# A change to a kernel

A Trainium2 kernel in raw Bass. Each change is traced through the code before it is run; then its result is given, and at the end why.

## The inputs

The reference program's inputs, by name, type and shape:

~~~text
dense_ctx: float32 [512, 16]
ids: int32 [512, 39]
tbl_0: float32 [12500, 16]
tbl_1: float32 [1000, 16]
tbl_2: float32 [125000, 16]
tbl_3: float32 [12500, 16]
tbl_4: float32 [1250, 16]
tbl_5: float32 [1250, 16]
tbl_6: float32 [1250, 16]
tbl_7: float32 [12500, 16]
tbl_8: float32 [12500, 16]
tbl_9: float32 [125000, 16]
tbl_10: float32 [125000, 16]
tbl_11: float32 [1250, 16]
tbl_12: float32 [125000, 16]
tbl_13: float32 [125000, 16]
tbl_14: float32 [125000, 16]
tbl_15: float32 [1000, 16]
tbl_16: float32 [1000, 16]
tbl_17: float32 [1250, 16]
tbl_18: float32 [1000, 16]
tbl_19: float32 [1250, 16]
tbl_20: float32 [1250, 16]
tbl_21: float32 [1250, 16]
tbl_22: float32 [12500, 16]
tbl_23: float32 [12500, 16]
tbl_24: float32 [1000, 16]
tbl_25: float32 [1000, 16]
tbl_26: float32 [12500, 16]
tbl_27: float32 [125000, 16]
tbl_28: float32 [12500, 16]
tbl_29: float32 [12500, 16]
tbl_30: float32 [125000, 16]
tbl_31: float32 [1000, 16]
tbl_32: float32 [125000, 16]
tbl_33: float32 [1250, 16]
tbl_34: float32 [12500, 16]
tbl_35: float32 [12500, 16]
tbl_36: float32 [125000, 16]
tbl_37: float32 [125000, 16]
tbl_38: float32 [1250, 16]
W_top1: float32 [272, 512]
b_top1: float32 [512]
W_top2: float32 [512, 256]
b_top2: float32 [256]
W_top3: float32 [256, 1]
L0_rec_W0: float32 [1521, 128]
L0_rec_W1: float32 [2496, 128]
L0_rec_W2: float32 [2496, 128]
L0_rec_b0: float32 [128]
L0_rec_b1: float32 [128]
L0_rec_b2: float32 [128]
~~~

## The kernel

This version passes the check below.

~~~python
from contextlib import ExitStack
import concourse.bass as bass
from concourse import mybir
ALU = mybir.AluOpType
ACT = mybir.ActivationFunctionType
AX = mybir.AxisListType
F32 = mybir.dt.float32
F32R = mybir.dt.float32r
I32 = mybir.dt.int32
FIELDS = 39
DIM = 16
BATCH = 512
SIZE = 128
HALF = SIZE // 2
VOCAB = [12500, 1000, 125000, 12500, 1250, 1250, 1250, 12500, 12500, 125000, 125000, 1250, 125000,
         125000, 125000, 1000, 1000, 1250, 1000, 1250, 1250, 1250, 12500, 12500, 1000, 1000, 12500,
         125000, 12500, 12500, 125000, 1000, 125000, 1250, 12500, 12500, 125000, 125000, 1250]
COLS = 512
ROWS = COLS // DIM
CHUNKS = BATCH // ROWS
PER = 128 // ROWS
GATHERS = -(-FIELDS // PER)
LAST = (FIELDS - PER * (GATHERS - 1)) * ROWS
SHIFTS = 3
PAIR_ROWS = FIELDS * SHIFTS
TILES0 = 7
MIRRORED = range(1, 19)
ARRANGED = FIELDS + SHIFTS * TILES0 - 1
TILES = -(-FIELDS // 2)
PIECE = 4
PIECES = TILES // PIECE
RING = 4
MODES1 = "FVFFVFFVFF"
MODES0 = "VFFV"
MODES2 = "FFVFFVFFVF"
GROUPS1 = [(1, j, 2, m) for j, m in zip(range(0, TILES, 2), MODES1)]
GROUPS0 = [(0, j, min(2, TILES0 - j), m) for j, m in zip(range(0, TILES0, 2), MODES0)]
GROUPS2 = [(2, j, 2, m) for j, m in zip(range(0, TILES, 2), MODES2)]
GROUPS = GROUPS1 + GROUPS0 + GROUPS2
N1, N0 = len(GROUPS1), len(GROUPS0)
END1, END0 = N1 - 1, N1 + N0 - 1
LAYER0 = range(N1, N1 + N0)
GROUP_ROWS = {0: PAIR_ROWS, 1: 128, 2: 128}
PROLOGUE, FINAL = 0, CHUNKS
def earlier(g, run=None):
    if run == PROLOGUE:
        return GROUPS[N1:g]
    if run == FINAL and g > END0:
        return GROUPS0 + GROUPS[:N1] + GROUPS[END0 + 1:g]
    return GROUPS0 + GROUPS[:g]
def slot(g, run=None):
    return len(earlier(g, run)) % RING
def split_in(modes, groups=GROUPS):
    return sum(m in modes for *_, m in groups)
assert len(GROUPS) % RING == 0
def build(nc, table, ids, bases, dense, w0, w0_mirror, w1, w2, b0, b1, b2, wt1, bt1, wt2, bt2, wt3, out):
    ctx = ExitStack()
    def sb(name, shape, dt=F32):
        return ctx.enter_context(nc.sbuf_tensor(name, shape, dt))
    def ps(name):
        return ctx.enter_context(nc.psum_tensor(name, [128, COLS], F32))
    def sem(name):
        return ctx.enter_context(nc.semaphore(name))
    with ctx:
        x_scratch = nc.dram_tensor("x_scratch", [CHUNKS, ARRANGED + 1, COLS], F32, kind="Internal")
        ids_sb = sb("ids_sb", [128, CHUNKS * GATHERS], I32)
        bases_sb = sb("bases_sb", [128, GATHERS], I32)
        rows_now = sb("rows_now", [128, GATHERS], I32)
        gathered_x = sb("gathered_x", [128, GATHERS, DIM])
        w_raw = {0: sb("w0_raw", [PAIR_ROWS, TILES0, SIZE]), 1: sb("w1_raw", [128, TILES, SIZE]),
                 2: sb("w2_raw", [128, TILES, SIZE])}
        mirror = sb("mirror", [PAIR_ROWS, TILES0, SIZE])
        split_tiles, split_list = {}, []
        for layer, j, n, m in GROUPS0 + GROUPS1 + GROUPS2:
            if m != "F":
                split_list.append((layer, j, n, len(split_tiles)))
                for t in range(j, j + n):
                    split_tiles[layer, t] = len(split_tiles)
        w_hi = sb("w_hi", [128, len(split_tiles), SIZE], F32R)
        w_lo = sb("w_lo", [128, len(split_tiles), SIZE], F32R)
        bias = {0: sb("bias0", [128, 1]), 1: sb("bias1", [128, 1]), 2: sb("bias2", [128, 1])}
        x_pairs = sb("x_pairs", [128, TILES, COLS])
        x_same = sb("x_same", [PAIR_ROWS, COLS])
        x_shifted = sb("x_shifted", [PAIR_ROWS, TILES0, COLS])
        direct01 = sb("direct01", [128, COLS])
        direct2 = sb("direct2", [128, COLS])
        z = sb("z", [128, RING, 2, COLS])
        z_hi = sb("z_hi", [128, RING, 2, COLS], F32R)
        z_lo = sb("z_lo", [128, RING, 2, COLS], F32R)
        pooled01 = sb("pooled01", [128, BATCH])
        pooled2 = sb("pooled2", [128, BATCH])
        dense_sb = sb("dense_sb", [DIM, BATCH])
        wt1_sb = sb("wt1_sb", [128, 2, 512])
        wt1_dense = sb("wt1_dense", [DIM, 512])
        wt2_sb = sb("wt2_sb", [128, 4, 256])
        wt3_sb = sb("wt3_sb", [128, 2])
        bt1_sb = sb("bt1_sb", [128, 4])
        bt2_sb = sb("bt2_sb", [128, 2])
        top1 = x_pairs[:, 0:4, :]
        top2 = x_pairs[:, 4:6, :]
        y_sb = sb("y_sb", [128, BATCH // 128])
        acc = {0: ps("acc0"), 1: ps("acc1"), 2: ps("acc2")}
        top_acc = [ps("top_acc0"), ps("top_acc1")]
        y_acc = acc[0]
        h1 = ps("h1")
        h2 = ps("h2")
        ids_loaded = sem("ids_loaded")
        x_gathered = sem("x_gathered")
        scratch_written = sem("scratch_written")
        x_same_loaded = sem("x_same_loaded")
        x_shifted_loaded = sem("x_shifted_loaded")
        x_pairs_loaded = [sem(f"x_pairs_loaded{p}") for p in range(PIECES)]
        w_loaded = {n: sem(f"w{n}_loaded") for n in (0, 1, 2)}
        mirror_loaded = sem("mirror_loaded")
        top_loaded = sem("top_loaded")
        w0_summed = sem("w0_summed")
        w_hi_ready = sem("w_hi_ready")
        w_lo_ready = sem("w_lo_ready")
        mirror_cleared = sem("mirror_cleared")
        w_padded = sem("w_padded")
        z_ready = sem("z_ready")
        z_hi_ready = sem("z_hi_ready")
        z_lo_by_vector = sem("z_lo_by_vector")
        z_lo_by_gpsimd = sem("z_lo_by_gpsimd")
        z_used = sem("z_used")
        h1_ready = sem("h1_ready")
        h2_ready = sem("h2_ready")
        direct0_ready = sem("direct0_ready")
        direct1_ready = sem("direct1_ready")
        direct2_ready = sem("direct2_ready")
        pooled01_ready = sem("pooled01_ready")
        pooled2_ready = sem("pooled2_ready")
        top1_acc_ready = sem("top1_acc_ready")
        top1_ready = sem("top1_ready")
        top2_acc_ready = sem("top2_acc_ready")
        top2_ready = sem("top2_ready")
        y_acc_ready = sem("y_acc_ready")
        y_ready = sem("y_ready")
        out_written = sem("out_written")
        def made(i, g, run=None):
            return i * len(GROUPS) + (len(earlier(g, run)) + 1)
        def split_made(i, g, modes, run=None):
            return i * split_in(modes) + split_in(modes, earlier(g, run) + [GROUPS[g]])
        block = ctx.enter_context(nc.Block())
        @block.sync
        def _(sp):
            def write_scratch(c):
                sp.wait_ge(x_gathered, 16 * GATHERS * (c + 1))
                whole = PER * (GATHERS - 1)
                x_c = x_scratch[c, 0:whole, :].rearrange("(g f) (r d) -> (f r) g d", f=PER, d=DIM)
                sp.dma_start(x_c, gathered_x[:, 0:GATHERS - 1, :]).then_inc(scratch_written, 16)
                x_c = x_scratch[c, whole:FIELDS, :].rearrange("f (r d) -> (f r) d", d=DIM)
                sp.dma_start(x_c, gathered_x[0:LAST, GATHERS - 1, :]).then_inc(scratch_written, 16)
                again = (ARRANGED + 1 - FIELDS) // PER
                x_c = x_scratch[c, FIELDS:FIELDS + again * PER, :].rearrange(
                    "(g f) (r d) -> (f r) g d", f=PER, d=DIM)
                sp.dma_start(x_c, gathered_x[:, 0:again, :]).then_inc(scratch_written, 16)
            def load_layer0(c, written):
                sp.wait_ge(scratch_written, written)
                for k in range(SHIFTS):
                    rows = slice(FIELDS * k, FIELDS * (k + 1))
                    sp.dma_start(x_same[rows, :], x_scratch[c, 0:FIELDS, :]).then_inc(x_same_loaded, 16)
                    first = x_scratch[c, k:k + 1, :]
                    src = bass.AP(first.tensor, first.offset,
                                  [[COLS, FIELDS], [SHIFTS * COLS, TILES0], [1, COLS]])
                    sp.dma_start(x_shifted[rows, :, :], src).then_inc(x_shifted_loaded, 16)
            def load_pairs(c, p):
                for i in range(2):
                    first = x_scratch[c, 2 * PIECE * p + i:2 * PIECE * p + i + 1, :]
                    src = bass.AP(first.tensor, first.offset,
                                  [[0, HALF], [2 * COLS, PIECE], [1, COLS]])
                    sp.dma_start(x_pairs[HALF * i:HALF * (i + 1), PIECE * p:PIECE * (p + 1), :], src)\
                        .then_inc(x_pairs_loaded[p], 16)
            sp.dma_start(ids_sb[:, :], ids).then_inc(ids_loaded, 16)
            sp.dma_start(bases_sb[:, :], bases).then_inc(ids_loaded, 16)
            sp.dma_start(w_raw[0][:, :, :], w0).then_inc(w_loaded[0], 16)
            sp.wait_ge(mirror_cleared, 1)
            for k, t0, t1 in ((0, 1, 7), (1, 0, 6), (2, 0, 6)):
                rows = slice(FIELDS * k, FIELDS * (k + 1))
                sp.dma_start(mirror[rows, t0:t1, :], w0_mirror[rows, t0:t1, :])\
                    .then_inc(mirror_loaded, 16)
            for n, w in ((1, w1), (2, w2)):
                whole = FIELDS // 2
                sp.dma_start(w_raw[n][:, 0:whole, :],
                             w[0:128 * whole, :].rearrange("(t p) s -> p t s", p=128)).then_inc(w_loaded[n], 16)
                sp.dma_start(w_raw[n][0:HALF, whole, :], w[128 * whole:, :]).then_inc(w_loaded[n], 16)
            for n, b in ((0, b0), (1, b1), (2, b2)):
                sp.dma_start(bias[n][:, :], b.rearrange("(p a) -> p a", a=1)).then_inc(w_loaded[n], 16)
            write_scratch(0)
            load_layer0(0, 48)
            for p in range(PIECES):
                load_pairs(0, p)
            sp.dma_start(wt1_sb[:, :, :], wt1[0:256, :].rearrange("(t p) n -> p t n", p=128)).then_inc(top_loaded, 16)
            sp.dma_start(wt1_dense[:, :], wt1[256:, :]).then_inc(top_loaded, 16)
            sp.dma_start(wt2_sb[:, :, :], wt2.rearrange("(t p) n -> p t n", p=128)).then_inc(top_loaded, 16)
            sp.dma_start(wt3_sb[:, :], wt3).then_inc(top_loaded, 16)
            sp.dma_start(bt1_sb[:, :], bt1).then_inc(top_loaded, 16)
            sp.dma_start(bt2_sb[:, :], bt2).then_inc(top_loaded, 16)
            sp.dma_start(dense_sb[:, :], dense).then_inc(top_loaded, 16)
            write_scratch(1)
            sp.wait_ge(z_ready, N0)
            load_layer0(1, 96)
            def iteration(i, ahead):
                if ahead:
                    write_scratch(i + 2)
                    written = sp.snap(i * 48 + 48 * 3)
                    sp.wait_ge(z_ready, made(i, END0))
                    load_layer0(i + 2, written)
                for p in range(PIECES):
                    sp.wait_ge(z_ready, made(i, END0 + PIECE // 2 * (p + 1)))
                    load_pairs(i + 1, p)
            with sp.Fori(0, CHUNKS - 2) as i:
                iteration(i, True)
            iteration(CHUNKS - 2, False)
            sp.wait_ge(y_ready, 1)
            sp.dma_start(out.rearrange("(p t) a -> p (t a)", p=128), y_sb[:, :]).then_inc(out_written, 16)
            sp.wait_ge(out_written, 16)
        @block.gpsimd
        def _(pool):
            def gather(c):
                nc.gpsimd.tensor_tensor(rows_now[:, :], ids_sb[:, bass.ds(c * GATHERS, GATHERS)],
                                        bases_sb[:, :], ALU.add)
                pool.drain()
                for g in range(GATHERS):
                    n = 128 if g < GATHERS - 1 else LAST
                    nc.gpsimd.indirect_dma_start(
                        gathered_x[0:n, g, :], None, table,
                        bass.IndirectOffsetOnAxis(ap=rows_now[0:n, g:g + 1], axis=0)).then_inc(x_gathered, 16)
            def lows(i, groups, run=None):
                for g in groups:
                    layer, _, n, m = GROUPS[g]
                    if m == "G":
                        s = slot(g, run)
                        k = GROUP_ROWS[layer]
                        pool.wait_ge(z_hi_ready, split_made(i, g, "VG", run))
                        nc.gpsimd.tensor_tensor(z_lo[0:k, s, 0:n, :], z[0:k, s, 0:n, :],
                                                z_hi[0:k, s, 0:n, :].bitcast(F32), ALU.subtract)\
                            .then_inc(z_lo_by_gpsimd, 1)
            for n in (1, 2):
                nc.gpsimd.memset(w_raw[n][HALF:, TILES - 1, :], 0.0).then_inc(w_padded, 1)
            pool.wait_ge(w_padded, 2)
            pool.wait_ge(ids_loaded, 32)
            gather(0)
            pool.wait_ge(scratch_written, 48)
            gather(1)
            lows(0, LAYER0, PROLOGUE)
            with pool.Fori(0, CHUNKS - 2) as i:
                pool.wait_ge(scratch_written, i * 48 + 96)
                gather(i + 2)
                lows(i, range(len(GROUPS)))
            lows(CHUNKS - 2, range(len(GROUPS)))
            lows(CHUNKS - 1, [g for g in range(len(GROUPS)) if g not in LAYER0], FINAL)
        @block.vector
        def _(dve):
            def product(i, g, run=None):
                layer, j, n, m = GROUPS[g]
                s = slot(g, run)
                k = GROUP_ROWS[layer]
                if not (isinstance(i, int) and made(i, g, run) <= RING):
                    dve.wait_ge(z_used, made(i, g, run) - RING)
                if layer == 0:
                    if j == 0:
                        loads = i * 16 * SHIFTS + 16 * SHIFTS * (1 if run == PROLOGUE else 2)
                        dve.wait_ge(x_same_loaded, loads)
                        dve.wait_ge(x_shifted_loaded, loads)
                    in0, h = x_shifted[:, j:j + n, :], x_same[:, :]
                else:
                    if j % PIECE == 0:
                        dve.wait_ge(x_pairs_loaded[j // PIECE], i * 32 + 32)
                    if j == 0:
                        dve.wait_ge({1: h1_ready, 2: h2_ready}[layer], i * 2 + 2)
                    in0, h = x_pairs[:, j:j + n, :], {1: h1, 2: h2}[layer][:, :]
                nc.vector.tensor_tensor(z[0:k, s, 0:n, :], in0, h.unsqueeze(1).broadcast_to([k, n, COLS]),
                                        ALU.mult).then_inc(z_ready, 1)
            def low(i, g, run=None):
                layer, _, n, m = GROUPS[g]
                if m != "V":
                    return
                s = slot(g, run)
                k = GROUP_ROWS[layer]
                dve.wait_ge(z_hi_ready, split_made(i, g, "VG", run))
                nc.vector.tensor_tensor(z_lo[0:k, s, 0:n, :], z[0:k, s, 0:n, :],
                                        z_hi[0:k, s, 0:n, :].bitcast(F32), ALU.subtract)\
                    .then_inc(z_lo_by_vector, 1)
            def pool01(i):
                dve.wait_ge(direct0_ready, i + 1)
                dve.wait_ge(direct1_ready, i + 1)
                nc.vector.tensor_reduce(pooled01[:, bass.ds(i * ROWS, ROWS)],
                                        direct01[:, :].rearrange("p (r d) -> p r d", d=DIM),
                                        AX.X, ALU.add).then_inc(pooled01_ready, 1)
            def pool2(i):
                dve.wait_ge(direct2_ready, i + 1)
                nc.vector.tensor_reduce(pooled2[:, bass.ds(i * ROWS, ROWS)],
                                        direct2[:, :].rearrange("p (r d) -> p r d", d=DIM),
                                        AX.X, ALU.add).then_inc(pooled2_ready, 1)
            def iteration(i, run=None, first=False):
                todo = [g for g in range(len(GROUPS)) if not (run == FINAL and g in LAYER0)]
                for n, g in enumerate(todo):
                    early = run == FINAL and g == END0 + 1
                    if early:
                        low(i, END1, run)
                    product(i, g, run)
                    if n and not early:
                        low(i, todo[n - 1], run)
                    if g == 4 and not first:
                        pool2(i - 1)
                    if g == END0 + 2:
                        pool01(i)
                low(i, todo[-1], run)
            nc.vector.memset(mirror[:, :, :], 0.0).then_inc(mirror_cleared, 1)
            dve.wait_ge(mirror_loaded, 48)
            dve.wait_ge(w_loaded[0], 32)
            nc.vector.tensor_tensor(w_raw[0][:, :, :], w_raw[0][:, :, :], mirror[:, :, :], ALU.add)\
                .then_inc(w0_summed, 1)
            for n, (layer, t, m, q) in enumerate(split_list):
                k = GROUP_ROWS[layer]
                dve.wait_ge(w_hi_ready, n + 1)
                nc.vector.tensor_tensor(w_lo[0:k, q:q + m, :], w_raw[layer][:, t:t + m, :],
                                        w_hi[0:k, q:q + m, :].bitcast(F32), ALU.subtract).then_inc(w_lo_ready, 1)
            for g in LAYER0:
                product(0, g, PROLOGUE)
                if g > LAYER0[0]:
                    low(0, g - 1, PROLOGUE)
            low(0, END0, PROLOGUE)
            iteration(0, first=True)
            with dve.Fori(1, CHUNKS - 1) as i:
                iteration(i)
            iteration(CHUNKS - 1, FINAL)
            pool2(CHUNKS - 1)
            dve.wait_ge(y_acc_ready, 1)
            nc.vector.tensor_copy(y_sb[:, :], y_acc[:, 0:BATCH // 128]).then_inc(y_ready, 1)
        @block.scalar
        def _(act):
            def high(i, g, run=None):
                layer, _, n, m = GROUPS[g]
                if m == "F":
                    return
                s = slot(g, run)
                k = GROUP_ROWS[layer]
                act.wait_ge(z_ready, made(i, g, run))
                nc.scalar.activation(z_hi[0:k, s, 0:n, :], z[0:k, s, 0:n, :], ACT.Copy)\
                    .then_inc(z_hi_ready, 1)
            def relu(dst, layer, p0, done):
                nc.scalar.activation(dst, acc[layer][p0:p0 + HALF, :], ACT.Relu,
                                     bias=bias[layer][p0:p0 + HALF, :]).then_inc(done, 1)
            def finish0(c):
                act.wait_ge(z_used, made(0, END0, PROLOGUE) if isinstance(c, int) and c == 0 else
                            made(c - 1, END0))
                relu(h1[0:HALF, :], 0, 0, h1_ready)
                relu(h1[HALF:, :], 0, 0, h1_ready)
            def finish0_direct(c, first=False):
                if not first:
                    act.wait_ge(pooled01_ready, c)
                relu(direct01[HALF:, :], 0, HALF, direct0_ready)
            def finish1(c):
                act.wait_ge(z_used, made(c, END1))
                relu(h2[HALF:, :], 1, HALF, h2_ready)
                relu(h2[0:HALF, :], 1, HALF, h2_ready)
                relu(direct01[0:HALF, :], 1, 0, direct1_ready)
            def finish2(c, run=None):
                act.wait_ge(z_used, made(c, len(GROUPS) - 1, run))
                nc.scalar.activation(direct2[:, :], acc[2][:, :], ACT.Relu, bias=bias[2][:, :])\
                    .then_inc(direct2_ready, 1)
            def iteration(i, run=None, first=False):
                for g in range(len(GROUPS)):
                    if run == FINAL and g in LAYER0:
                        continue
                    high(i, g, run)
                    if g == 1 and not first:
                        finish2(i - 1)
                    if g == (END1 if run == FINAL else END1 + 2):
                        finish1(i)
                    if g == END0 + 2 and run != FINAL:
                        finish0(i + 1)
                        finish0_direct(i + 1)
            act.wait_ge(w0_summed, 1)
            for n, (layer, t, m, q) in enumerate(split_list):
                k = GROUP_ROWS[layer]
                if layer and split_list[n - 1][0] != layer:
                    act.wait_ge(w_loaded[layer], 48)
                    act.wait_ge(w_padded, layer)
                nc.scalar.activation(w_hi[0:k, q:q + m, :], w_raw[layer][:, t:t + m, :], ACT.Copy)\
                    .then_inc(w_hi_ready, 1)
            for g in LAYER0:
                high(0, g, PROLOGUE)
            finish0(0)
            finish0_direct(0, first=True)
            iteration(0, first=True)
            with act.Fori(1, CHUNKS - 1) as i:
                iteration(i)
            iteration(CHUNKS - 1, FINAL)
            finish2(CHUNKS - 1, FINAL)
            act.wait_ge(top_loaded, 16 * 7)
            for m in range(4):
                act.wait_ge(top1_acc_ready, m + 1)
                nc.scalar.activation(top1[:, m, :], top_acc[m % 2][:, :], ACT.Relu,
                                     bias=bt1_sb[:, m:m + 1]).then_inc(top1_ready, 1)
            for m in range(2):
                act.wait_ge(top2_acc_ready, m + 1)
                nc.scalar.activation(top2[:, m, :], top_acc[m % 2][:, :], ACT.Relu,
                                     bias=bt2_sb[:, m:m + 1]).then_inc(top2_ready, 1)
        @block.tensor
        def _(pe):
            def group(i, g, run=None):
                layer, j, n, m = GROUPS[g]
                s = slot(g, run)
                k = GROUP_ROWS[layer]
                tiles = TILES if layer else TILES0
                if m == "F":
                    pe.wait_ge(z_ready, made(i, g, run))
                else:
                    lo_ready = {"V": z_lo_by_vector, "G": z_lo_by_gpsimd}[m]
                    pe.wait_ge(lo_ready, split_made(i, g, m, run))
                for t in range(j, j + n):
                    if m == "F":
                        parts = [(w_raw[layer][:, t, :], z)]
                    else:
                        q = split_tiles[layer, t]
                        parts = [(w_lo[0:k, q, :], z_hi), (w_hi[0:k, q, :], z_hi), (w_hi[0:k, q, :], z_lo)]
                    for u, (w, of) in enumerate(parts):
                        last = nc.tensor.matmul(acc[layer][:, :], w, of[0:k, s, t - j, :],
                                                start=(t == 0 and u == 0),
                                                stop=(t == tiles - 1 and u == len(parts) - 1))
                last.then_inc(z_used, 1)
            def iteration(i, run=None):
                for g in range(len(GROUPS)):
                    layer = GROUPS[g][0]
                    if run == FINAL and layer == 0:
                        continue
                    if g == N1:
                        pe.wait_ge(h1_ready, i * 2 + 2)
                        pe.wait_ge(direct0_ready, i + 1)
                    group(i, g, run)
            pe.wait_ge(w0_summed, 1)
            pe.wait_ge(w_lo_ready, sum(layer == 0 for layer, *_ in split_list))
            for g in LAYER0:
                group(0, g, PROLOGUE)
            pe.wait_ge(w_loaded[1], 48)
            pe.wait_ge(w_loaded[2], 48)
            pe.wait_ge(w_padded, 2)
            pe.wait_ge(w_lo_ready, len(split_list))
            with pe.Fori(0, CHUNKS - 1) as i:
                iteration(i)
            iteration(CHUNKS - 1, FINAL)
            pe.wait_ge(top_loaded, 16 * 7)
            pe.wait_ge(pooled01_ready, CHUNKS)
            pe.wait_ge(pooled2_ready, CHUNKS)
            for m in range(4):
                if m >= 2:
                    pe.wait_ge(top1_ready, m - 1)
                at = slice(128 * m, 128 * (m + 1))
                a = top_acc[m % 2][:, :]
                nc.tensor.matmul(a, wt1_sb[:, 0, at], pooled01[:, :], start=True, stop=False)
                nc.tensor.matmul(a, wt1_dense[:, at], dense_sb[:, :], start=False, stop=False)
                nc.tensor.matmul(a, wt1_sb[:, 1, at], pooled2[:, :], start=False, stop=True)\
                    .then_inc(top1_acc_ready, 1)
            pe.wait_ge(top1_ready, 4)
            for m in range(2):
                for t in range(4):
                    last = nc.tensor.matmul(top_acc[m][:, :], wt2_sb[:, t, 128 * m:128 * (m + 1)],
                                            top1[:, t, :], start=(t == 0), stop=(t == 3))
                last.then_inc(top2_acc_ready, 1)
            pe.wait_ge(top2_ready, 2)
            four = BATCH // 128
            for t in range(four):
                for m in range(2):
                    last = nc.tensor.matmul(y_acc[:, t:t + 1], top2[:, m, t::four], wt3_sb[:, m:m + 1],
                                            start=(m == 0), stop=(m == 1))
            last.then_inc(y_acc_ready, 1)
def kernel(**inputs):
    import numpy as np
    import concourse.bacc as bacc
    from concourse import mybir as mb
    from concourse.bass_utils import run_bass_kernel_spmd as run
    a = {k: np.asarray(v) for k, v in inputs.items()}
    table = np.concatenate([a[f"tbl_{f}"] for f in range(FIELDS)])
    starts = np.concatenate([[0], np.cumsum(VOCAB)[:-1]]).astype(np.int32)
    padded = np.zeros((BATCH, GATHERS * PER), a["ids"].dtype)
    padded[:, :FIELDS] = a["ids"]
    ids = padded.reshape(CHUNKS, ROWS, GATHERS, PER).transpose(3, 1, 0, 2).reshape(128, CHUNKS * GATHERS)
    bases = np.zeros(GATHERS * PER, np.int32)
    bases[:FIELDS] = starts
    bases = np.repeat(bases.reshape(GATHERS, PER).T, ROWS, axis=0)
    r = a["L0_rec_W0"].reshape(FIELDS, FIELDS, SIZE)
    f = np.arange(FIELDS)[None, :, None]
    s = SHIFTS * np.arange(TILES0)[None, None, :] + np.arange(SHIFTS)[:, None, None]
    other = (f + s) % FIELDS
    w0 = r[f, other].reshape(PAIR_ROWS, TILES0, SIZE)
    w0_mirror = r[other, f].reshape(PAIR_ROWS, TILES0, SIZE)
    swap = np.r_[HALF:SIZE, 0:HALF]
    wt1 = a["W_top1"][np.r_[HALF:SIZE, 0:HALF, SIZE:272]]
    given = {
        "table": table, "ids": ids, "bases": bases, "dense": a["dense_ctx"].T,
        "w0": w0, "w0_mirror": w0_mirror, "w1": a["L0_rec_W1"][:, swap], "w2": a["L0_rec_W2"],
        "b0": a["L0_rec_b0"], "b1": a["L0_rec_b1"][swap], "b2": a["L0_rec_b2"],
        "wt1": wt1, "bt1": a["b_top1"].reshape(4, 128).T, "wt2": a["W_top2"],
        "bt2": a["b_top2"].reshape(2, 128).T, "wt3": a["W_top3"].reshape(2, 128).T,
    }
    nc = bacc.Bacc("TRN2", target_bir_lowering=False, num_devices=1)
    arrays, aps = {}, {}
    for name, x in given.items():
        x = np.ascontiguousarray(x)
        arrays[name + "_dram"] = x
        aps[name] = nc.dram_tensor(name + "_dram", x.shape, mb.dt.from_np(x.dtype), kind="ExternalInput").ap()
    out = nc.dram_tensor("out_dram", (BATCH, 1), mb.dt.float32, kind="ExternalOutput").ap()
    build(nc, **aps, out=out)
    result = run(nc, [arrays], core_ids=[0])
    return result.results[0]["out_dram"]
~~~

## The check

Each version is built for the chip and then run in the instruction-level simulator with its race detector on. The run must end, and the outputs must be finite and agree with the reference within bounds. A version can fail by a data race, a semaphore race, a deadlock, NaN or inf, wrong values, a read of memory that it has not written, or a refusal by the build. The simulator fills memory that was never written with NaN and refuses most reads of bytes that still belong to an earlier tile.

## Change 1, to the kernel above

~~~diff
--- before.py
+++ after.py
@@ -24,12 +24,15 @@
 SHIFTS = 3
 PAIR_ROWS = FIELDS * SHIFTS
 TILES0 = 7
+PARTS0 = [(0, 2), (2, TILES0)]
 MIRRORED = range(1, 19)
 ARRANGED = FIELDS + SHIFTS * TILES0 - 1
 TILES = -(-FIELDS // 2)
 PIECE = 4
 PIECES = TILES // PIECE
-RING = 4
+GATHER_FROM = 1
+RING = 6
+SPLIT_RING = 4
 MODES1 = "FVFFVFFVFF"
 MODES0 = "VFFV"
 MODES2 = "FFVFFVFFVF"
@@ -52,7 +55,20 @@
     return len(earlier(g, run)) % RING
 def split_in(modes, groups=GROUPS):
     return sum(m in modes for *_, m in groups)
-assert len(GROUPS) % RING == 0
+TOWER_PARTS = [(0, 384), (384, BATCH)]
+def split_slot(g, run=None):
+    return split_in("VG", earlier(g, run)) % SPLIT_RING
+def last_use(i, g, run=None):
+    if run == PROLOGUE:
+        before = [(n + 1, x) for n, x in enumerate(GROUPS[N1:g])]
+    elif isinstance(i, int) and i == 0:
+        before = [(n + 1, x) for n, x in enumerate(GROUPS0 + GROUPS[:g])]
+    else:
+        now = earlier(g, run)[N0:]
+        before = [(n + 1 + N0 - len(GROUPS), x) for n, x in enumerate(GROUPS + now)]
+    before = [n for n, (*_, m) in before if m in "VG"]
+    return before[-SPLIT_RING] if len(before) >= SPLIT_RING else None
+assert len(GROUPS) % RING == 0 and split_in("VG") % SPLIT_RING == 0
 def build(nc, table, ids, bases, dense, w0, w0_mirror, w1, w2, b0, b1, b2, wt1, bt1, wt2, bt2, wt3, out):
     ctx = ExitStack()
     def sb(name, shape, dt=F32):
@@ -81,12 +97,12 @@
         bias = {0: sb("bias0", [128, 1]), 1: sb("bias1", [128, 1]), 2: sb("bias2", [128, 1])}
         x_pairs = sb("x_pairs", [128, TILES, COLS])
         x_same = sb("x_same", [PAIR_ROWS, COLS])
-        x_shifted = sb("x_shifted", [PAIR_ROWS, TILES0, COLS])
+        x_shifted = sb("x_shifted", [128, TILES0, COLS])
         direct01 = sb("direct01", [128, COLS])
         direct2 = sb("direct2", [128, COLS])
         z = sb("z", [128, RING, 2, COLS])
-        z_hi = sb("z_hi", [128, RING, 2, COLS], F32R)
-        z_lo = sb("z_lo", [128, RING, 2, COLS], F32R)
+        z_hi = sb("z_hi", [128, SPLIT_RING, 2, COLS], F32R)
+        z_lo = sb("z_lo", [128, SPLIT_RING, 2, COLS], F32R)
         pooled01 = sb("pooled01", [128, BATCH])
         pooled2 = sb("pooled2", [128, BATCH])
         dense_sb = sb("dense_sb", [DIM, BATCH])
@@ -96,19 +112,19 @@
         wt3_sb = sb("wt3_sb", [128, 2])
         bt1_sb = sb("bt1_sb", [128, 4])
         bt2_sb = sb("bt2_sb", [128, 2])
-        top1 = x_pairs[:, 0:4, :]
-        top2 = x_pairs[:, 4:6, :]
-        y_sb = sb("y_sb", [128, BATCH // 128])
+        top1 = x_shifted[:, 0:4, :]
+        top2 = x_shifted[:, 4:6, :]
+        y_sb = sb("y_sb", [1, BATCH])
         acc = {0: ps("acc0"), 1: ps("acc1"), 2: ps("acc2")}
         top_acc = [ps("top_acc0"), ps("top_acc1")]
-        y_acc = acc[0]
+        y_acc = acc[0][0:1, :]
         h1 = ps("h1")
         h2 = ps("h2")
         ids_loaded = sem("ids_loaded")
         x_gathered = sem("x_gathered")
         scratch_written = sem("scratch_written")
         x_same_loaded = sem("x_same_loaded")
-        x_shifted_loaded = sem("x_shifted_loaded")
+        x_shifted_loaded = [sem(f"x_shifted_loaded{p}") for p in range(len(PARTS0))]
         x_pairs_loaded = [sem(f"x_pairs_loaded{p}") for p in range(PIECES)]
         w_loaded = {n: sem(f"w{n}_loaded") for n in (0, 1, 2)}
         mirror_loaded = sem("mirror_loaded")
@@ -160,10 +176,13 @@
                 for k in range(SHIFTS):
                     rows = slice(FIELDS * k, FIELDS * (k + 1))
                     sp.dma_start(x_same[rows, :], x_scratch[c, 0:FIELDS, :]).then_inc(x_same_loaded, 16)
-                    first = x_scratch[c, k:k + 1, :]
-                    src = bass.AP(first.tensor, first.offset,
-                                  [[COLS, FIELDS], [SHIFTS * COLS, TILES0], [1, COLS]])
-                    sp.dma_start(x_shifted[rows, :, :], src).then_inc(x_shifted_loaded, 16)
+                for part, (t0, t1) in enumerate(PARTS0):
+                    for k in range(SHIFTS):
+                        rows = slice(FIELDS * k, FIELDS * (k + 1))
+                        first = x_scratch[c, SHIFTS * t0 + k:SHIFTS * t0 + k + 1, :]
+                        src = bass.AP(first.tensor, first.offset,
+                                      [[COLS, FIELDS], [SHIFTS * COLS, t1 - t0], [1, COLS]])
+                        sp.dma_start(x_shifted[rows, t0:t1, :], src).then_inc(x_shifted_loaded[part], 16)
             def load_pairs(c, p):
                 for i in range(2):
                     first = x_scratch[c, 2 * PIECE * p + i:2 * PIECE * p + i + 1, :]
@@ -173,83 +192,78 @@
                         .then_inc(x_pairs_loaded[p], 16)
             sp.dma_start(ids_sb[:, :], ids).then_inc(ids_loaded, 16)
             sp.dma_start(bases_sb[:, :], bases).then_inc(ids_loaded, 16)
-            sp.dma_start(w_raw[0][:, :, :], w0).then_inc(w_loaded[0], 16)
-            sp.wait_ge(mirror_cleared, 1)
-            for k, t0, t1 in ((0, 1, 7), (1, 0, 6), (2, 0, 6)):
-                rows = slice(FIELDS * k, FIELDS * (k + 1))
-                sp.dma_start(mirror[rows, t0:t1, :], w0_mirror[rows, t0:t1, :])\
-                    .then_inc(mirror_loaded, 16)
-            for n, w in ((1, w1), (2, w2)):
-                whole = FIELDS // 2
-                sp.dma_start(w_raw[n][:, 0:whole, :],
-                             w[0:128 * whole, :].rearrange("(t p) s -> p t s", p=128)).then_inc(w_loaded[n], 16)
-                sp.dma_start(w_raw[n][0:HALF, whole, :], w[128 * whole:, :]).then_inc(w_loaded[n], 16)
-            for n, b in ((0, b0), (1, b1), (2, b2)):
-                sp.dma_start(bias[n][:, :], b.rearrange("(p a) -> p a", a=1)).then_inc(w_loaded[n], 16)
             write_scratch(0)
             load_layer0(0, 48)
             for p in range(PIECES):
                 load_pairs(0, p)
-            sp.dma_start(wt1_sb[:, :, :], wt1[0:256, :].rearrange("(t p) n -> p t n", p=128)).then_inc(top_loaded, 16)
-            sp.dma_start(wt1_dense[:, :], wt1[256:, :]).then_inc(top_loaded, 16)
-            sp.dma_start(wt2_sb[:, :, :], wt2.rearrange("(t p) n -> p t n", p=128)).then_inc(top_loaded, 16)
-            sp.dma_start(wt3_sb[:, :], wt3).then_inc(top_loaded, 16)
-            sp.dma_start(bt1_sb[:, :], bt1).then_inc(top_loaded, 16)
-            sp.dma_start(bt2_sb[:, :], bt2).then_inc(top_loaded, 16)
-            sp.dma_start(dense_sb[:, :], dense).then_inc(top_loaded, 16)
             write_scratch(1)
             sp.wait_ge(z_ready, N0)
             load_layer0(1, 96)
             def iteration(i, ahead):
-                if ahead:
-                    write_scratch(i + 2)
-                    written = sp.snap(i * 48 + 48 * 3)
-                    sp.wait_ge(z_ready, made(i, END0))
-                    load_layer0(i + 2, written)
                 for p in range(PIECES):
                     sp.wait_ge(z_ready, made(i, END0 + PIECE // 2 * (p + 1)))
                     load_pairs(i + 1, p)
+                if ahead:
+                    write_scratch(i + 2)
+                    load_layer0(i + 2, i * 48 + 48 * 3)
             with sp.Fori(0, CHUNKS - 2) as i:
                 iteration(i, True)
             iteration(CHUNKS - 2, False)
             sp.wait_ge(y_ready, 1)
-            sp.dma_start(out.rearrange("(p t) a -> p (t a)", p=128), y_sb[:, :]).then_inc(out_written, 16)
+            sp.dma_start(out.rearrange("b a -> a b"), y_sb[:, :]).then_inc(out_written, 16)
             sp.wait_ge(out_written, 16)
         @block.gpsimd
         def _(pool):
-            def gather(c):
+            def find_rows(c):
                 nc.gpsimd.tensor_tensor(rows_now[:, :], ids_sb[:, bass.ds(c * GATHERS, GATHERS)],
                                         bases_sb[:, :], ALU.add)
                 pool.drain()
-                for g in range(GATHERS):
-                    n = 128 if g < GATHERS - 1 else LAST
-                    nc.gpsimd.indirect_dma_start(
-                        gathered_x[0:n, g, :], None, table,
-                        bass.IndirectOffsetOnAxis(ap=rows_now[0:n, g:g + 1], axis=0)).then_inc(x_gathered, 16)
-            def lows(i, groups, run=None):
-                for g in groups:
-                    layer, _, n, m = GROUPS[g]
-                    if m == "G":
-                        s = slot(g, run)
-                        k = GROUP_ROWS[layer]
-                        pool.wait_ge(z_hi_ready, split_made(i, g, "VG", run))
-                        nc.gpsimd.tensor_tensor(z_lo[0:k, s, 0:n, :], z[0:k, s, 0:n, :],
-                                                z_hi[0:k, s, 0:n, :].bitcast(F32), ALU.subtract)\
-                            .then_inc(z_lo_by_gpsimd, 1)
+            def gather(g):
+                n = 128 if g < GATHERS - 1 else LAST
+                nc.gpsimd.indirect_dma_start(
+                    gathered_x[0:n, g, :], None, table,
+                    bass.IndirectOffsetOnAxis(ap=rows_now[0:n, g:g + 1], axis=0)).then_inc(x_gathered, 16)
+            def low(i, g, run=None):
+                layer, _, n, _ = GROUPS[g]
+                s, q = slot(g, run), split_slot(g, run)
+                k = GROUP_ROWS[layer]
+                pool.wait_ge(z_hi_ready, split_made(i, g, "VG", run))
+                nc.gpsimd.tensor_tensor(z_lo[0:k, q, 0:n, :], z[0:k, s, 0:n, :],
+                                        z_hi[0:k, q, 0:n, :].bitcast(F32), ALU.subtract)\
+                    .then_inc(z_lo_by_gpsimd, 1)
+            mine = [g for g in range(len(GROUPS)) if GROUPS[g][3] == "G"]
             for n in (1, 2):
                 nc.gpsimd.memset(w_raw[n][HALF:, TILES - 1, :], 0.0).then_inc(w_padded, 1)
             pool.wait_ge(w_padded, 2)
             pool.wait_ge(ids_loaded, 32)
-            gather(0)
+            find_rows(0)
+            for g in range(GATHERS):
+                gather(g)
             pool.wait_ge(scratch_written, 48)
-            gather(1)
-            lows(0, LAYER0, PROLOGUE)
+            find_rows(1)
+            for g in range(GATHERS):
+                gather(g)
+            for g in LAYER0:
+                if g in mine:
+                    low(0, g, PROLOGUE)
             with pool.Fori(0, CHUNKS - 2) as i:
-                pool.wait_ge(scratch_written, i * 48 + 96)
-                gather(i + 2)
-                lows(i, range(len(GROUPS)))
-            lows(CHUNKS - 2, range(len(GROUPS)))
-            lows(CHUNKS - 1, [g for g in range(len(GROUPS)) if g not in LAYER0], FINAL)
+                done = 0
+                for n, g in enumerate(mine or [None]):
+                    if n == GATHER_FROM:
+                        pool.wait_ge(scratch_written, i * 48 + 96)
+                        find_rows(i + 2)
+                    if n >= GATHER_FROM:
+                        upto = -(-GATHERS * (n - GATHER_FROM + 1) // max(1, len(mine) - GATHER_FROM))
+                        for q in range(done, upto):
+                            gather(q)
+                        done = upto
+                    if mine:
+                        low(i, g)
+            for g in mine:
+                low(CHUNKS - 2, g)
+            for g in mine:
+                if g not in LAYER0:
+                    low(CHUNKS - 1, g, FINAL)
         @block.vector
         def _(dve):
             def product(i, g, run=None):
@@ -259,11 +273,13 @@
                 if not (isinstance(i, int) and made(i, g, run) <= RING):
                     dve.wait_ge(z_used, made(i, g, run) - RING)
                 if layer == 0:
+                    loads = i * 16 * SHIFTS + 16 * SHIFTS * (1 if run == PROLOGUE else 2)
                     if j == 0:
-                        loads = i * 16 * SHIFTS + 16 * SHIFTS * (1 if run == PROLOGUE else 2)
                         dve.wait_ge(x_same_loaded, loads)
-                        dve.wait_ge(x_shifted_loaded, loads)
-                    in0, h = x_shifted[:, j:j + n, :], x_same[:, :]
+                    for part, (t0, _) in enumerate(PARTS0):
+                        if j == t0:
+                            dve.wait_ge(x_shifted_loaded[part], loads)
+                    in0, h = x_shifted[0:k, j:j + n, :], x_same[:, :]
                 else:
                     if j % PIECE == 0:
                         dve.wait_ge(x_pairs_loaded[j // PIECE], i * 32 + 32)
@@ -276,11 +292,11 @@
                 layer, _, n, m = GROUPS[g]
                 if m != "V":
                     return
-                s = slot(g, run)
+                s, q = slot(g, run), split_slot(g, run)
                 k = GROUP_ROWS[layer]
                 dve.wait_ge(z_hi_ready, split_made(i, g, "VG", run))
-                nc.vector.tensor_tensor(z_lo[0:k, s, 0:n, :], z[0:k, s, 0:n, :],
-                                        z_hi[0:k, s, 0:n, :].bitcast(F32), ALU.subtract)\
+                nc.vector.tensor_tensor(z_lo[0:k, q, 0:n, :], z[0:k, s, 0:n, :],
+                                        z_hi[0:k, q, 0:n, :].bitcast(F32), ALU.subtract)\
                     .then_inc(z_lo_by_vector, 1)
             def pool01(i):
                 dve.wait_ge(direct0_ready, i + 1)
@@ -327,18 +343,20 @@
                 iteration(i)
             iteration(CHUNKS - 1, FINAL)
             pool2(CHUNKS - 1)
-            dve.wait_ge(y_acc_ready, 1)
-            nc.vector.tensor_copy(y_sb[:, :], y_acc[:, 0:BATCH // 128]).then_inc(y_ready, 1)
+            dve.wait_ge(y_acc_ready, len(TOWER_PARTS))
+            nc.vector.tensor_copy(y_sb[:, :], y_acc).then_inc(y_ready, 1)
         @block.scalar
         def _(act):
             def high(i, g, run=None):
                 layer, _, n, m = GROUPS[g]
                 if m == "F":
                     return
-                s = slot(g, run)
-                k = GROUP_ROWS[layer]
+                s, q = slot(g, run), split_slot(g, run)
+                k = GROUP_ROWS[layer]
+                if last_use(i, g, run) is not None:
+                    act.wait_ge(z_used, i * len(GROUPS) + last_use(i, g, run))
                 act.wait_ge(z_ready, made(i, g, run))
-                nc.scalar.activation(z_hi[0:k, s, 0:n, :], z[0:k, s, 0:n, :], ACT.Copy)\
+                nc.scalar.activation(z_hi[0:k, q, 0:n, :], z[0:k, s, 0:n, :], ACT.Copy)\
                     .then_inc(z_hi_ready, 1)
             def relu(dst, layer, p0, done):
                 nc.scalar.activation(dst, acc[layer][p0:p0 + HALF, :], ACT.Relu,
@@ -361,6 +379,16 @@
                 act.wait_ge(z_used, made(c, len(GROUPS) - 1, run))
                 nc.scalar.activation(direct2[:, :], acc[2][:, :], ACT.Relu, bias=bias[2][:, :])\
                     .then_inc(direct2_ready, 1)
+            def tower_relus(part):
+                b0, b1 = TOWER_PARTS[part]
+                for m in range(4):
+                    act.wait_ge(top1_acc_ready, 4 * part + m + 1)
+                    nc.scalar.activation(top1[:, m, b0:b1], top_acc[m % 2][:, b0:b1], ACT.Relu,
+                                         bias=bt1_sb[:, m:m + 1]).then_inc(top1_ready, 1)
+                for m in range(2):
+                    act.wait_ge(top2_acc_ready, 2 * part + m + 1)
+                    nc.scalar.activation(top2[:, m, b0:b1], top_acc[m % 2][:, b0:b1], ACT.Relu,
+                                         bias=bt2_sb[:, m:m + 1]).then_inc(top2_ready, 1)
             def iteration(i, run=None, first=False):
                 for g in range(len(GROUPS)):
                     if run == FINAL and g in LAYER0:
@@ -370,9 +398,32 @@
                         finish2(i - 1)
                     if g == (END1 if run == FINAL else END1 + 2):
                         finish1(i)
+                        if run == FINAL:
+                            act.wait_ge(top_loaded, 16 * 7)
+                            tower_relus(0)
                     if g == END0 + 2 and run != FINAL:
                         finish0(i + 1)
                         finish0_direct(i + 1)
+            act.dma_start(w_raw[0][:, :, :], w0).then_inc(w_loaded[0], 16)
+            act.wait_ge(mirror_cleared, 1)
+            for k, t0, t1 in ((0, 1, 7), (1, 0, 6), (2, 0, 6)):
+                rows = slice(FIELDS * k, FIELDS * (k + 1))
+                act.dma_start(mirror[rows, t0:t1, :], w0_mirror[rows, t0:t1, :])\
+                    .then_inc(mirror_loaded, 16)
+            for n, b in ((0, b0), (1, b1), (2, b2)):
+                act.dma_start(bias[n][:, :], b.rearrange("(p a) -> p a", a=1)).then_inc(w_loaded[n], 16)
+            for n, w in ((1, w1), (2, w2)):
+                whole = FIELDS // 2
+                act.dma_start(w_raw[n][:, 0:whole, :],
+                              w[0:128 * whole, :].rearrange("(t p) s -> p t s", p=128)).then_inc(w_loaded[n], 16)
+                act.dma_start(w_raw[n][0:HALF, whole, :], w[128 * whole:, :]).then_inc(w_loaded[n], 16)
+            act.dma_start(wt1_sb[:, :, :], wt1[0:256, :].rearrange("(t p) n -> p t n", p=128)).then_inc(top_loaded, 16)
+            act.dma_start(wt1_dense[:, :], wt1[256:, :]).then_inc(top_loaded, 16)
+            act.dma_start(wt2_sb[:, :, :], wt2.rearrange("(t p) n -> p t n", p=128)).then_inc(top_loaded, 16)
+            act.dma_start(wt3_sb[:, :], wt3).then_inc(top_loaded, 16)
+            act.dma_start(bt1_sb[:, :], bt1).then_inc(top_loaded, 16)
+            act.dma_start(bt2_sb[:, :], bt2).then_inc(top_loaded, 16)
+            act.dma_start(dense_sb[:, :], dense).then_inc(top_loaded, 16)
             act.wait_ge(w0_summed, 1)
             for n, (layer, t, m, q) in enumerate(split_list):
                 k = GROUP_ROWS[layer]
@@ -390,15 +441,7 @@
                 iteration(i)
             iteration(CHUNKS - 1, FINAL)
             finish2(CHUNKS - 1, FINAL)
-            act.wait_ge(top_loaded, 16 * 7)
-            for m in range(4):
-                act.wait_ge(top1_acc_ready, m + 1)
-                nc.scalar.activation(top1[:, m, :], top_acc[m % 2][:, :], ACT.Relu,
-                                     bias=bt1_sb[:, m:m + 1]).then_inc(top1_ready, 1)
-            for m in range(2):
-                act.wait_ge(top2_acc_ready, m + 1)
-                nc.scalar.activation(top2[:, m, :], top_acc[m % 2][:, :], ACT.Relu,
-                                     bias=bt2_sb[:, m:m + 1]).then_inc(top2_ready, 1)
+            tower_relus(1)
         @block.tensor
         def _(pe):
             def group(i, g, run=None):
@@ -413,18 +456,48 @@
                     pe.wait_ge(lo_ready, split_made(i, g, m, run))
                 for t in range(j, j + n):
                     if m == "F":
-                        parts = [(w_raw[layer][:, t, :], z)]
+                        parts = [(w_raw[layer][:, t, :], z[0:k, s, t - j, :])]
                     else:
-                        q = split_tiles[layer, t]
-                        parts = [(w_lo[0:k, q, :], z_hi), (w_hi[0:k, q, :], z_hi), (w_hi[0:k, q, :], z_lo)]
+                        q, r = split_tiles[layer, t], split_slot(g, run)
+                        hi, lo = z_hi[0:k, r, t - j, :], z_lo[0:k, r, t - j, :]
+                        parts = [(w_lo[0:k, q, :], hi), (w_hi[0:k, q, :], hi), (w_hi[0:k, q, :], lo)]
                     for u, (w, of) in enumerate(parts):
-                        last = nc.tensor.matmul(acc[layer][:, :], w, of[0:k, s, t - j, :],
+                        last = nc.tensor.matmul(acc[layer][:, :], w, of,
                                                 start=(t == 0 and u == 0),
                                                 stop=(t == tiles - 1 and u == len(parts) - 1))
                 last.then_inc(z_used, 1)
+            def tower(part):
+                b0, b1 = TOWER_PARTS[part]
+                pe.wait_ge(top_loaded, 16 * 7)
+                pe.wait_ge(pooled01_ready, b1 // ROWS)
+                pe.wait_ge(pooled2_ready, b1 // ROWS)
+                for m in range(4):
+                    if m >= 2:
+                        pe.wait_ge(top1_ready, 4 * part + m - 1)
+                    elif part:
+                        pe.wait_ge(top2_ready, 2 * part)
+                    at = slice(128 * m, 128 * (m + 1))
+                    a = top_acc[m % 2][:, b0:b1]
+                    nc.tensor.matmul(a, wt1_sb[:, 0, at], pooled01[:, b0:b1], start=True, stop=False)
+                    nc.tensor.matmul(a, wt1_dense[:, at], dense_sb[:, b0:b1], start=False, stop=False)
+                    nc.tensor.matmul(a, wt1_sb[:, 1, at], pooled2[:, b0:b1], start=False, stop=True)\
+                        .then_inc(top1_acc_ready, 1)
+                pe.wait_ge(top1_ready, 4 * part + 4)
+                for m in range(2):
+                    for t in range(4):
+                        last = nc.tensor.matmul(top_acc[m][:, b0:b1], wt2_sb[:, t, 128 * m:128 * (m + 1)],
+                                                top1[:, t, b0:b1], start=(t == 0), stop=(t == 3))
+                    last.then_inc(top2_acc_ready, 1)
+                for m in range(2):
+                    pe.wait_ge(top2_ready, 2 * part + m + 1)
+                    last = nc.tensor.matmul(y_acc[:, b0:b1], wt3_sb[:, m:m + 1], top2[:, m, b0:b1],
+                                            start=(m == 0), stop=(m == 1))
+                last.then_inc(y_acc_ready, 1)
             def iteration(i, run=None):
                 for g in range(len(GROUPS)):
                     layer = GROUPS[g][0]
+                    if run == FINAL and g == END0 + 1:
+                        tower(0)
                     if run == FINAL and layer == 0:
                         continue
                     if g == N1:
@@ -442,31 +515,7 @@
             with pe.Fori(0, CHUNKS - 1) as i:
                 iteration(i)
             iteration(CHUNKS - 1, FINAL)
-            pe.wait_ge(top_loaded, 16 * 7)
-            pe.wait_ge(pooled01_ready, CHUNKS)
-            pe.wait_ge(pooled2_ready, CHUNKS)
-            for m in range(4):
-                if m >= 2:
-                    pe.wait_ge(top1_ready, m - 1)
-                at = slice(128 * m, 128 * (m + 1))
-                a = top_acc[m % 2][:, :]
-                nc.tensor.matmul(a, wt1_sb[:, 0, at], pooled01[:, :], start=True, stop=False)
-                nc.tensor.matmul(a, wt1_dense[:, at], dense_sb[:, :], start=False, stop=False)
-                nc.tensor.matmul(a, wt1_sb[:, 1, at], pooled2[:, :], start=False, stop=True)\
-                    .then_inc(top1_acc_ready, 1)
-            pe.wait_ge(top1_ready, 4)
-            for m in range(2):
-                for t in range(4):
-                    last = nc.tensor.matmul(top_acc[m][:, :], wt2_sb[:, t, 128 * m:128 * (m + 1)],
-                                            top1[:, t, :], start=(t == 0), stop=(t == 3))
-                last.then_inc(top2_acc_ready, 1)
-            pe.wait_ge(top2_ready, 2)
-            four = BATCH // 128
-            for t in range(four):
-                for m in range(2):
-                    last = nc.tensor.matmul(y_acc[:, t:t + 1], top2[:, m, t::four], wt3_sb[:, m:m + 1],
-                                            start=(m == 0), stop=(m == 1))
-            last.then_inc(y_acc_ready, 1)
+            tower(1)
 def kernel(**inputs):
     import numpy as np
     import concourse.bacc as bacc
~~~

### Trace

1. The diff, hunk by hunk.
 - Constants: `PARTS0`, `GATHER_FROM = 1`, `RING` 4 to 6, `SPLIT_RING = 4`. The three `MODES` strings are untouched.
 - Helpers `TOWER_PARTS`, `split_slot`, `last_use`, and a second condition in the assert.
 - Buffers: `x_shifted` on 128 partitions, `z` with 6 slots, `z_hi`/`z_lo` with 4; `top1`/`top2` alias `x_shifted`; `y_sb` is `[1, 512]`; `y_acc` is row 0 of `acc0`.
 - Semaphores: `x_shifted_loaded` becomes a list of two.
 - sync: weight and tower loads leave; the pair loads come ahead of `write_scratch(i + 2)` and `load_layer0`; the output view changes.
 - gpsimd: `gather` splits into `find_rows` and `gather(g)`; the loop over chunks is rewritten.
 - vector: part waits, `split_slot` in `low`, last copy from `y_acc`.
 - scalar: `last_use` wait, `tower_relus`, weight DMAs at the head.
 - tensor: split operands by `split_slot`, `tower(part)` run for part 0 in the FINAL run before group 14, and for part 1 at the end.

2. Constants. `GROUPS` has 10 + 4 + 10 = 24 entries; 24 % 6 = 0. Split groups sit at indices 1, 4, 7, 10, 13, 16, 19, 22, which is 8; 8 % 4 = 0. Both conditions of the assert hold. `z` grows by 8 KiB per partition and `y_sb` to 2 KiB; the large buffers add up to about 177 KiB against roughly 208 KiB usable.

3. Is a `z` slot overwritten early? The product waits `made(i, g, run) - RING`. For i = 0, g = 2, `made` is 7, so it waits for `z_used` 1, the group that had slot 0. For looped i, g = 0 waits for 24i − 1, which is 23 at i = 1. `z_used` follows the PE's group, which follows the low, which follows the high, so every reader of the slot is covered.

4. Is a `z_hi` slot overwritten early? At i = 0, g = 7, the earlier splits have ordinals 1, 4, 6 and 9; `before[-4]` is 1, the prologue's first group, which had split slot 0. For i ≥ 1, g = 1, the last four are indices 13, 16, 19, 22; the first gives 13 + 1 + 4 − 24 = −6, so the wait is 24i − 6, equal to `made(i - 1, 13)`. `act.wait_ge(z_used, i * len(GROUPS) + last_use(i, g, run))` closes it, and `z_lo` follows through `z_hi_ready`.

5. Layer 0 loads. Part 1 starts at row 3·2 + k; its highest row is 6 + 2 + 38 + 12 = 58, within the 60 scratch rows. Each part gets 3 DMAs of 16 per chunk, which matches `loads`. The products wait at j = 0 and j = 2, and rows 117 to 127 are excluded by `x_shifted[0:k, j:j + n, :]`. The overwrite in `load_layer0(i + 2, ...)` comes after a wait for `made(i, 23)`, later than the last reader, `made(i, 13)`.

6. Scalar head. `w_loaded[0]` gets w0 and b0, 32 in all; `w_loaded[1]` and `[2]` get three DMAs each, 48. `mirror_cleared` comes from the first vector instruction. No circular wait arises here.

7. The gpsimd loop. `mine = [g for g in range(len(GROUPS)) if GROUPS[g][3] == "G"]`. Which groups qualify? `MODES1` is "FVFFVFFVFF", `MODES0` is "VFFV", `MODES2` is "FFVFFVFFVF". No letter is G, so `mine` is empty.
 The loop `for n, g in enumerate(mine or [None])` therefore has one trip, n = 0, g = None. `if n == GATHER_FROM` compares 0 with 1 and is false. `if n >= GATHER_FROM` is false as well. `if mine` is false. The body of `pool.Fori(0, CHUNKS - 2)` issues no `wait_ge`, no `find_rows` and no `gather`.

8. Is there another gather for chunk 2 onward? Before the loop, chunks 0 and 1 are gathered, 10 DMAs each (`GATHERS` = 10), bringing `x_gathered` to 320. After the loop there are only `low` calls over an empty list. Nothing else increments `x_gathered`.
 On sync, `iteration(0, True)` runs the five pair loads and then `write_scratch(2)`, whose first line is `sp.wait_ge(x_gathered, 16 * GATHERS * (c + 1))`, with the value 16 · 10 · 3 = 480. The semaphore stays at 320, so sync stops there in its first trip.

9. What follows downstream. Vector finishes iteration 0: layer 0 of chunk 1 needs `x_same_loaded` 96, which prologue loads supplied. In iteration 1, group 10 needs 48 + 96 = 144, but `load_layer0(2, ...)` is never reached. Vector stops, then scalar at the next `z_ready` or `z_used`, and PE at the next group. The output DMA on sync is behind the stuck wait as well, so the run cannot end.

10. Could something fail before that point? Until then chunks 0 and 1 are handled. `load_pairs(1, p)` reads scratch chunk 1, whose writing was awaited through `load_layer0(1, 96)`. Reloading a piece follows `sp.wait_ge(z_ready, made(i, END0 + PIECE // 2 * (p + 1)))`, which covers the last layer-2 reader of that piece; its layer-1 readers come earlier still. `finish0`, `finish1` and `finish2` keep their waits. The 320 increments and the scratch waits are met only by full counts. No race or unwritten read shows in that stretch.

11. The tower, briefly, though it is never reached. `tower(0)` needs pooled counts of 12, available in the FINAL run. `elif part: pe.wait_ge(top2_ready, 2 * part)` guards reuse of `top_acc`. The y matmul writes partition 0 of `acc0`; the `h1` readers of that half are ordered through the layer-1 product's `h1_ready` wait, and `finish0_direct` reads partitions 64 to 127, another quadrant, which the Trainium skill says does not collide. A second `start` clears written bits of the bank and not the data, so the columns of part 0 stay readable.

12. Weighing. The missing gathers are certain on every schedule: sync waits for 480 while only 320 can ever arrive. An empty loop body on gpsimd leaves a small chance that the builder objects first, and the Trainium skill does not say so. The forecast is a hang in sync's first trip, with the other engines following in the next iteration.

Verdict before the run: it deadlocks (chance of passing: 2 in 100).

### Result

The version deadlocked.

~~~text
DeadlockException: Deadlock detected!
simulate(): machine quiescent with 18 timeline(s) still parked — deadlock:
  The program has branches, so an instruction said to be still to come may never run.
  Core 0: SP is stuck at I-1259 (FusedRegOps, just before kernel.py:167): x_gathered (Sem101) is 320 and must be >= 480. Everything found on this core that adds to it has run; PL I-313 (DMACopy, kernel.py:223) is the last in program order.
  Core 0: PE is stuck at I-999 (Matmult, kernel.py:465): z_lo_by_vector (Sem123) is 13 and must be >= 14. DVE I-467 (TensorTensor, kernel.py:298) adds 1 on each pass of its loop, and DVE is stuck in that loop at 
~~~

## Trying a fix

Steps 7 and 8 found this fault: 320 on `x_gathered` is two chunks of ten gathers, and 480 is sync's demand for chunk 2. The cut message's PE line follows from it. A repair must clamp the starting trip for a `mine` shorter than two.

~~~diff
--- before.py
+++ after.py
@@ -249,10 +249,11 @@
             with pool.Fori(0, CHUNKS - 2) as i:
                 done = 0
+                start = min(GATHER_FROM, max(0, len(mine) - 1))
                 for n, g in enumerate(mine or [None]):
-                    if n == GATHER_FROM:
+                    if n == start:
                         pool.wait_ge(scratch_written, i * 48 + 96)
                         find_rows(i + 2)
-                    if n >= GATHER_FROM:
-                        upto = -(-GATHERS * (n - GATHER_FROM + 1) // max(1, len(mine) - GATHER_FROM))
+                    if n >= start:
+                        upto = -(-GATHERS * (n - start + 1) // max(1, len(mine) - start))
                         for q in range(done, upto):
                             gather(q)
~~~

With `mine` empty, `start` is 0 and `upto` is 10, so each of the 14 trips waits for the previous scratch write and then issues ten gathers; sync's 480 is reached. No buffer grows. The new risk is code the hang hid: loop iterations from 1 on, the FINAL run's ring counts, and the tower with its second `start` in shared banks. Their counts agree when recounted, so a pass is likely. Chance of passing: 86 in 100.

The patched version passed the check.

The run confirms that the gathers of chunks 2 to 15 are issued and that the code past the hang holds in the simulator; the patched version was not run on a chip. The patch cures the fault and gives up no part of the change while `mine` is empty. "A repair must clamp the starting trip" is too strong: with these modes `GATHER_FROM = 0` would also issue every gather.

## Why change 1 failed

The deciding rule is in the code: a wait needs increments that some instruction issues. Before the change `gather(i + 2)` stood unconditionally in the gpsimd loop, with its `scratch_written` wait in front, so the mode strings could not remove it. A chip would hang too; the Trainium skill's page on debugging hangs lists unsatisfiable semaphore waits as a cause.

The trace in hindsight. Steps 7 and 8 decided it, and they hold. The result settles step 12's doubt whether the builder objects to the empty gpsimd loop body: the program was built and simulated. Step 9's order is borne out by where PE stopped. The tower of step 11 was not reached in the failing version; the patched version ran it and passed.

To carry over. When unconditional work is spread over a list of other work with a starting offset, run the loop by hand with the list's actual length, zero included, and count the semaphore increments that remain.
